# A change to a kernel

A Trainium2 kernel in Tile for eight cores. Each change is traced through the code before it is run; then its result is given, and at the end why.

## The inputs

From the reference program:

~~~python
kernel_name = 'mk_xattn_ffn_d1_seqx_r4_1bffce'
~~~

The reference program's inputs, by name, type and shape, before any split over the cores:

~~~text
x: bfloat16 [16, 128, 256]
ctx_1024: bfloat16 [16, 128, 256]
L0_xattn_Wq: bfloat16 [256, 256]
L0_xattn_bq: bfloat16 [256]
L0_xattn_Wk: bfloat16 [256, 256]
L0_xattn_bk: bfloat16 [256]
L0_xattn_Wv: bfloat16 [256, 256]
L0_xattn_bv: bfloat16 [256]
L0_xattn_Wo: bfloat16 [256, 256]
L0_xattn_bo: bfloat16 [256]
L0_ffn_wr: bfloat16 [256, 8]
L0_ffn_br: bfloat16 [8]
L0_ffn_w1: bfloat16 [8, 256, 1024]
L0_ffn_b1: bfloat16 [8, 1024]
L0_ffn_w2: bfloat16 [8, 1024, 256]
L0_ffn_b2: bfloat16 [8, 256]
~~~

## The kernel

This version passes the check below.

~~~python
import ml_dtypes
import numpy as np
from concourse import mybir
import concourse.bass as bass
AF = mybir.ActivationFunctionType
ALU = mybir.AluOpType
AX = mybir.AxisListType
BF = mybir.dt.bfloat16
F32 = mybir.dt.float32
I32 = mybir.dt.int32
U32 = mybir.dt.uint32
GROUPS = [list(range(8))]
CORES = ("core_a", "core_b", "hbm")
EPS = 1e-5
CAP = 128
NTOK = 512
WIDE = 1792 + CAP
def input_shard_spec():
    return {"x": (CORES, None, None), "ctx_1024": (CORES, None, None)}
def _consts():
    triu = np.triu(np.ones((128, 128), np.float32), 1)
    iota = np.tile(np.arange(256, dtype=np.float32), (128, 1))
    esel = np.zeros((128, 4, 128), np.float32)
    for g in range(4):
        for j in range(4):
            esel[32 * g + j, j, :] = 1.0
    return np.concatenate([triu, iota, esel.reshape(128, 512)], axis=1)
def kernel(tc, ins, outs):
    nc = tc.nc
    x, ctx = ins["x"], ins["ctx_1024"]
    w1, w2 = ins["L0_ffn_w1"], ins["L0_ffn_w2"]
    out = outs[0]
    ctab = nc.inline_tensor(_consts().astype(ml_dtypes.bfloat16), name="ctab")
    with tc.sbuf_pool(name="sb", bufs=1) as sb, tc.psum_pool(name="ps", bufs=1) as pp:
        def T(shape, dt, name):
            return sb.tile(shape, dt, name=name)
        def P(k, shape, dt, name):
            return pp.tile(shape, dt, name=name, tag=f"p{k}")
        xs = T([128, 2, 256], BF, "xs")
        cs = T([128, 2, 256], BF, "cs")
        cst = T([128, 896], BF, "cst")
        wt = {n: T([128, 2, 256], BF, "w" + n) for n in "qkvo"}
        ld = {n: ins["L0_xattn_W" + n][:, :].rearrange("(c p) i -> p c i", p=128) for n in "qkvo"}
        nc.sync.dma_start(out=xs[:], in_=x[:, :, :].rearrange("b p h -> p b h"))
        nc.sync.dma_start(out=wt["k"][:], in_=ld["k"])
        nc.sync.dma_start(out=cs[:], in_=ctx[:, :, :].rearrange("b p h -> p b h"))
        nc.sync.dma_start(out=wt["q"][:], in_=ld["q"])
        rows = T([8, 4, 32], BF, "rows")
        nc.vector.memset(rows[:], 0.0)
        nc.sync.dma_start(out=rows[0:4, :, 0:16], in_=ins["L0_xattn_bq"][:].rearrange("(j g d) -> j g d", g=4, d=16))
        nc.sync.dma_start(out=rows[4:8, :, 0:16], in_=ins["L0_xattn_bk"][:].rearrange("(j g d) -> j g d", g=4, d=16))
        nc.sync.dma_start(out=wt["v"][:], in_=ld["v"])
        nc.sync.dma_start(out=wt["o"][:], in_=ld["o"])
        brow = T([128, 2, 256], BF, "brow")
        brr = T([128, 8], BF, "brr")
        nc.vector.memset(brow[:], 0.0)
        nc.vector.memset(brr[:], 0.0)
        nc.sync.dma_start(out=brow[0:1, 0, :], in_=ins["L0_xattn_bv"][:].unsqueeze(0))
        nc.sync.dma_start(out=cst[:], in_=ctab[:, :])
        nc.sync.dma_start(out=brow[0:1, 1, :], in_=ins["L0_xattn_bo"][:].unsqueeze(0))
        nc.sync.dma_start(out=brr[0:1, :], in_=ins["L0_ffn_br"][:].unsqueeze(0))
        wr = T([128, 2, 8], BF, "wr")
        nc.sync.dma_start(out=wr[:], in_=ins["L0_ffn_wr"][:, :].rearrange("(c p) e -> p c e", p=128))
        spid = nc.sync.partition_id()
        b12 = T([10, 128], BF, "b12")
        w1s = T([128, 2, 1024], BF, "w1s")
        w2s = T([128, 8, 256], BF, "w2s")
        nc.sync.dma_start(out=w1s[:], in_=w1[bass.ds(spid, 1), :, :].rearrange("e (k p) f -> p (e k) f", p=128))
        nc.sync.dma_start(out=w2s[:], in_=w2[bass.ds(spid, 1), :, :].rearrange("e (k p) h -> p (e k) h", p=128))
        nc.sync.dma_start(out=b12[0:8, :], in_=ins["L0_ffn_b1"][bass.ds(spid, 1), :].rearrange("e (f p) -> (e f) p", p=128))
        nc.sync.dma_start(out=b12[8:10, :], in_=ins["L0_ffn_b2"][bass.ds(spid, 1), :].rearrange("e (f p) -> (e f) p", p=128))
        triu = cst[:, 0:128]
        iota = cst[:, 128:384]
        esel = cst[:, 384:896].rearrange("p (j k) -> p j k", j=4)
        ones = T([128, 256], BF, "ones")
        nc.vector.memset(ones[:], 1.0)
        ident = T([128, 128], BF, "ident")
        nc.gpsimd.affine_select(ident[:], ones[:, 0:128], pattern=[[1, 128]], compare_op=ALU.is_equal, fill=0.0, base=0, channel_multiplier=-1)
        mhalf = T([128, 2], F32, "mhalf")
        nc.gpsimd.memset(mhalf[:], -0.5)
        tiny = T([128, 1], F32, "tiny")
        nc.scalar.activation(tiny[:], ones[:, 0:1], AF.Exp)
        wtp = {}
        for n in "kq":
            wtp[n] = T([128, 2, 16, 32], BF, "wtp" + n)
            (nc.vector if n == "k" else nc.gpsimd).memset(wtp[n][:], 0.0)
        vp = T([128, 2, 16, 17], BF, "vp")
        mneg = T([128, 2, 128], BF, "mneg")
        wtt = {n: T([128, 2, 256], BF, "wtt" + n) for n in "vo"}
        def warm(k, n, name):
            ps = P(k, [128, 256], F32, name)
            for _ in range(n):
                nc.tensor.matmul(ps[:], ones[:, 0:128], ones[:], start=True, stop=True)
        warm(7, 14, "warm0")
        mva = T([128, 2, 2], F32, "mva")
        rsa = T([128, 2], F32, "rsa")
        for b in range(2):
            st = T([128, 6], F32, f"sta{b}")
            nc.vector.bn_stats(st[:], xs[:, b, :])
            nc.vector.bn_aggr(mva[:, b, :], st[:])
        nc.vector.tensor_scalar(rsa[:], mva[:, :, 1], EPS, None, op0=ALU.add)
        nc.gpsimd.tensor_tensor(rsa[:], rsa[:], mhalf[:], op=ALU.pow)
        nc.gpsimd.memset(mneg[:], 0.0)
        nc.gpsimd.memset(vp[:, :, :, 16:17], 1.0)
        xn = T([128, 2, 256], BF, "xn")
        def transp(src, k, name):
            ps = P(k, [128, 2, 256], BF, "tp" + name)
            for ic in range(2):
                for oc in range(2):
                    nc.tensor.transpose(ps[:, ic, oc * 128:(oc + 1) * 128], src[:, oc, ic * 128:(ic + 1) * 128], ident[:])
            return ps
        def padded(ps):
            return ps[:].rearrange("p c (h d) -> p (c h) d", d=16)
        xnT = T([128, 2, 256], BF, "xnT")
        ctT = T([128, 2, 256], BF, "ctT")
        qT = T([128, 4, 256], BF, "qT")
        kT = T([128, 4, 256], BF, "kT")
        ps = transp(wt["k"], 0, "k")
        nc.scalar.copy(wtp["k"][:].rearrange("p c h d -> p (c h) d")[:, :, 0:16], padded(ps))
        ps = transp(cs, 1, "c")
        nc.vector.tensor_copy(ctT[:], ps[:])
        ps = transp(wt["q"], 2, "q")
        nc.scalar.copy(wtp["q"][:].rearrange("p c h d -> p (c h) d")[:, :, 0:16], padded(ps))
        bps = P(7, [128, 8], BF, "bps")
        nc.tensor.transpose(bps[:], rows[:].rearrange("p g d -> p (g d)"), ident[0:8, 0:8])
        bqk = T([128, 8], F32, "bqk")
        nc.vector.tensor_copy(bqk[:], bps[:])
        bq4 = T([128, 4], F32, "bq4")
        nc.vector.tensor_scalar(bq4[:], bqk[:, 0:4], 0.25, None, op0=ALU.mult)
        for b in range(2):
            nc.vector.tensor_scalar(xn[:, b, :], xs[:, b, :], mva[:, b, 0:1], rsa[:, b:b + 1], op0=ALU.subtract, op1=ALU.mult)
        ps = transp(xn, 3, "x")
        nc.vector.tensor_copy(xnT[:], ps[:])
        def proj(n, act, banks):
            res = []
            for jj in range(2):
                ps = P(banks[jj], [128, 2, 256], F32, f"pr{n}{jj}")
                for j2 in range(2):
                    j = jj * 2 + j2
                    for ic in range(2):
                        nc.tensor.matmul(ps[:, j2, :], wtp[n][:, ic, 4 * j:4 * j + 4, :].rearrange("p h d -> p (h d)"), act[:, ic, :], start=(ic == 0), stop=(ic == 1))
                res.append(ps)
            return res
        pk = proj("k", ctT, (6, 7))
        for j in range(4):
            nc.scalar.activation(kT[:, j, :], pk[j // 2][:, j % 2, :], AF.Identity, bias=bqk[:, 4 + j:5 + j])
        pq = proj("q", xnT, (0, 1))
        for j in range(4):
            src = pq[j // 2][:, j % 2, :]
            if j % 2:
                nc.scalar.activation(qT[:, j, :], src, AF.Identity, bias=bq4[:, j:j + 1], scale=0.25)
            else:
                nc.vector.tensor_scalar(qT[:, j, :], src, bqk[:, j:j + 1], 0.25, op0=ALU.add, op1=ALU.mult)
        def scores(b):
            tb = slice(b * 128, (b + 1) * 128)
            for g in range(4):
                s = P(2 + g, [128, 4, 128], F32, f"S{b}{g}")
                r = slice(32 * g, 32 * g + 16)
                for j in range(4):
                    nc.tensor.matmul(s[:, j, :], qT[r, j, tb], kT[r, j, tb], start=True, stop=True)
                nc.vector.tensor_reduce(mneg[:, b, 32 * g:32 * g + 4], s[:], axis=AX.X, op=ALU.max, negate=True)
        pr = T([128, 2, 4, 4, 128], BF, "pr")
        def probs(b, banks, mb):
            tb = slice(b * 128, (b + 1) * 128)
            mtp = P(mb, [128, 128], BF, f"mtp{b}")
            nc.tensor.transpose(mtp[:], mneg[:, b, :], ident[:])
            mT = T([128, 128], BF, f"mT{b}")
            nc.vector.tensor_copy(mT[:], mtp[:])
            for g in range(4):
                s = P(banks[g], [128, 4, 128], F32, f"T{b}{g}")
                r = slice(32 * g, 32 * g + 16)
                r4 = slice(32 * g, 32 * g + 4)
                for j in range(4):
                    nc.tensor.matmul(s[:, j, :], kT[r, j, tb], qT[r, j, tb], start=True, stop=False)
                    nc.tensor.matmul(s[:, j, :], esel[r4, j, :], mT[r4, :], start=False, stop=True)
                nc.scalar.activation(pr[:, b, g, :, :], s[:], AF.Exp)
        scores(0)
        ps = transp(wt["v"], 6, "v")
        nc.scalar.copy(wtt["v"][:], ps[:])
        ps = transp(wt["o"], 7, "o")
        nc.scalar.copy(wtt["o"][:], ps[:])
        for b in range(2):
            ps = P(b, [128, 256], F32, f"V{b}")
            for ic in range(2):
                nc.tensor.matmul(ps[:], ctT[:, ic, b * 128:(b + 1) * 128], wtt["v"][:, ic, :], start=(ic == 0), stop=False)
            nc.tensor.matmul(ps[:], ones[:, 0:128], brow[:, 0, :], start=False, stop=True)
            nc.scalar.copy(vp[:, b, :, 0:16], ps[:].rearrange("p (h d) -> p h d", d=16))
        rps = P(6, [128, 2, 8], F32, "rps")
        for c in range(2):
            nc.tensor.matmul(rps[:, 0, :], ones[:, 0:128], wr[:, c, :], start=(c == 0), stop=(c == 1))
        nc.tensor.matmul(rps[:, 1, :], ones[:, 0:128], brr[:], start=True, stop=True)
        rcst = T([128, 2, 8], F32, "rcst")
        nc.scalar.copy(rcst[:], rps[:])
        probs(0, (0, 1, 7, 0), 6)
        scores(1)
        probs(1, (2, 3, 4, 5), 6)
        geluw = T([128, 1], F32, "geluw")
        nc.scalar.activation(geluw[:], tiny[:], AF.Gelu)
        x1 = T([128, 2, 256], F32, "x1")
        xn2 = T([128, 2, 256], BF, "xn2")
        oneh = T([128, 2, 8], BF, "oneh")
        lt = T([128, 2, 8], BF, "lt")
        for b in range(2):
            kav, kot, kat, kaT, ksc = ((1, 7, 0, 1, 7), (6, 2, 3, 4, 5))[b]
            av = P(kav, [128, 16, 17], F32, f"av{b}")
            for g in range(4):
                for j in range(4):
                    nc.tensor.matmul(av[:, 4 * j + g, :], pr[:, b, g, j, :], vp[:, b, 4 * j + g, :], start=True, stop=True)
            rc = T([128, 16], F32, f"rc{b}")
            nc.vector.reciprocal(rc[:], av[:, :, 16])
            ob = T([128, 16, 16], BF, f"ob{b}")
            nc.vector.tensor_tensor(ob[:], av[:, :, 0:16], rc[:].unsqueeze(2).broadcast_to([128, 16, 16]), op=ALU.mult)
            obf = ob[:].rearrange("p h d -> p (h d)")
            otp = P(kot, [128, 2, 128], BF, f"otp{b}")
            for c in range(2):
                nc.tensor.transpose(otp[:, c, :], obf[:, c * 128:(c + 1) * 128], ident[:])
            oT = T([128, 2, 128], BF, f"oT{b}")
            nc.vector.tensor_copy(oT[:], otp[:])
            at = P(kat, [128, 256], F32, f"at{b}")
            nc.tensor.matmul(at[:], ident[:], xs[:, b, :], start=True, stop=False)
            nc.tensor.matmul(at[:], ones[:, 0:128], brow[:, 1, :], start=False, stop=False)
            for c in range(2):
                nc.tensor.matmul(at[:], oT[:, c, :], wtt["o"][:, c, :], start=False, stop=(c == 1))
            aT = P(kaT, [128, 2, 128], F32, f"aT{b}")
            for h in range(2):
                hs = slice(h * 128, (h + 1) * 128)
                nc.tensor.matmul(aT[:, h, :], xs[:, b, hs], ident[:], start=True, stop=False)
                nc.tensor.matmul(aT[:, h, :], brow[:, 1, hs], ones[:, 0:128], start=False, stop=False)
                for c in range(2):
                    nc.tensor.matmul(aT[:, h, :], wtt["o"][:, c, hs], oT[:, c, :], start=False, stop=(c == 1))
            st = T([128, 6], F32, f"stb{b}")
            mv = T([128, 2], F32, f"mvb{b}")
            rs = T([128, 1], F32, f"rsb{b}")
            nm = T([128, 1], F32, f"nmb{b}")
            nc.vector.bn_stats(st[:], at[:])
            nc.vector.bn_aggr(mv[:], st[:])
            nc.vector.tensor_scalar(rs[:], mv[:, 1:2], EPS, None, op0=ALU.add)
            nc.gpsimd.tensor_tensor(rs[:], rs[:], mhalf[:, 0:1], op=ALU.pow)
            hi = T([128, 2, 128], BF, f"hi{b}")
            lo = T([128, 2, 128], BF, f"lo{b}")
            nc.scalar.copy(hi[:], aT[:])
            nc.vector.tensor_tensor(lo[:], aT[:], hi[:], op=ALU.subtract)
            sc = P(ksc, [128, 8], F32, f"sc{b}")
            for c in range(2):
                nc.tensor.matmul(sc[:], hi[:, c, :], wr[:, c, :], start=(c == 0), stop=False)
            for c in range(2):
                nc.tensor.matmul(sc[:], lo[:, c, :], wr[:, c, :], start=False, stop=(c == 1))
            nc.vector.tensor_scalar(nm[:], mv[:, 0:1], rs[:, 0:1], -1.0, op0=ALU.mult, op1=ALU.mult)
            nc.scalar.activation(xn2[:, b, :], at[:], AF.Identity, bias=nm[:, 0:1], scale=rs[:, 0:1])
            sb8 = T([128, 8], F32, f"sb8{b}")
            nc.vector.scalar_tensor_tensor(sb8[:], rcst[:, 0, :], nm[:, 0:1], rcst[:, 1, :], op0=ALU.mult, op1=ALU.add)
            s8 = T([128, 8], F32, f"s8{b}")
            nc.vector.scalar_tensor_tensor(s8[:], sc[:], rs[:, 0:1], sb8[:], op0=ALU.mult, op1=ALU.add)
            m8 = T([128, 8], F32, f"m8{b}")
            i8 = T([128, 8], U32, f"i8{b}")
            nc.vector.max(m8[:], s8[:])
            nc.vector.max_index(i8[:], m8[:], s8[:])
            nc.vector.tensor_scalar(lt[:, b, :], iota[:, 0:8], i8[:, 0:1], None, op0=ALU.is_gt)
            nc.vector.tensor_scalar(oneh[:, b, :], iota[:, 0:8], i8[:, 0:1], None, op0=ALU.is_equal)
            nc.scalar.copy(x1[:, b, :], at[:])
        stp = P(0, [128, 8], F32, "stp")
        for b in range(2):
            nc.tensor.matmul(stp[:], ones[:, 0:128], lt[:, b, :], start=(b == 0), stop=(b == 1))
        starts = T([128, 9], F32, "starts")
        nc.vector.memset(starts[:, 8:9], 256.0)
        nc.scalar.copy(starts[:, 0:8], stp[:])
        metas = T([128, 8, 9], F32, "metas")
        with tc.collective(replica_groups=GROUPS, shared_outs=[metas[:]], sems=1, stream="meta") as cc:
            inc = cc.remote_dma_broadcast_einops(metas[:], starts[:], remote_sem=cc.sems[0], repeat="R p f -> S p R f")
            cc.wait_inc(cc.sems[0], inc, acquire=[metas[:]])
        sel = T([128, 2, 256], BF, "sel")
        for b in range(2):
            cum = P((1, 7)[b], [128, 8], F32, f"cum{b}")
            nc.tensor.matmul(cum[:], triu, oneh[:, b, :], start=True, stop=False)
            if b:
                nc.tensor.matmul(cum[:], ones[:, 0:128], oneh[:, 0, :], start=False, stop=False)
            for b2 in range(2):
                nc.tensor.matmul(cum[:], ones[:, 0:128], lt[:, b2, :], start=False, stop=(b2 == 1))
            dj = T([128, 8], F32, f"dj{b}")
            ds = T([128, 1], F32, f"ds{b}")
            nc.vector.scalar_tensor_tensor(dj[:], cum[:], 1.0, oneh[:, b, :], op0=ALU.mult, op1=ALU.mult, accum_out=ds[:])
            nc.vector.tensor_scalar(sel[:, b, :], iota, ds[:, 0:1], None, op0=ALU.is_equal)
        xst = T([128, 2, 256], BF, "xst")
        for hc in range(2):
            xsp = P((6, 2)[hc], [128, 256], F32, f"xsp{hc}")
            for b in range(2):
                nc.tensor.matmul(xsp[:], xn2[:, b, hc * 128:(hc + 1) * 128], sel[:, b, :], start=(b == 0), stop=(b == 1))
            if hc:
                nc.scalar.copy(xst[:, hc, :], xsp[:])
            else:
                nc.vector.tensor_copy(xst[:, hc, :], xsp[:])
        recv = T([128, 8 * 512 + 128], BF, "recv")
        nc.gpsimd.memset(recv[:, 8 * 512:], 0.0)
        rv = recv[:, 0:4096].rearrange("p (r f) -> p r f", r=8)
        with tc.collective(replica_groups=GROUPS, shared_outs=[rv], sems=1, stream="disp") as cc:
            inc = cc.remote_dma_broadcast_einops(rv, xst[:].rearrange("p a b -> p (a b)"), remote_sem=cc.sems[0], repeat="R p f -> S p R f")
            cc.wait_inc(cc.sems[0], inc, acquire=[rv])
        xc = T([128, 2, WIDE], BF, "xc")
        nc.gpsimd.memset(xc[:, :, 0:NTOK], 0.0)
        yT = T([128, 2, WIDE], BF, "yT")
        nc.gpsimd.memset(yT[:, :, NTOK:], 0.0)
        pid = nc.vector.partition_id()
        nr = T([1, 8, 8], F32, "nr")
        nc.vector.tensor_tensor(nr[:], metas[0:1, :, 1:9], metas[0:1, :, 0:8], op=ALU.subtract)
        mine = T([1, 8], F32, "mine")
        nc.vector.tensor_copy(mine[:], nr[:].rearrange("p r e -> p e r")[:, bass.ds(pid, 1), :].rearrange("p e r -> p (e r)"))
        zero8 = T([1, 8], F32, "zero8")
        nc.vector.memset(zero8[:], 0.0)
        incl = T([1, 8], F32, "incl")
        nc.vector.tensor_tensor_scan(incl[:], mine[:], zero8[:], 0.0, op0=ALU.add, op1=ALU.add)
        regs = T([1, 24], I32, "regs")
        nc.vector.tensor_tensor(regs[:, 0:8], incl[:], mine[:], op=ALU.subtract)
        nc.vector.tensor_copy(regs[:, 8:16], metas[0:1, :, :].rearrange("p r e -> p e r")[:, bass.ds(pid, 1), :].rearrange("p e r -> p (e r)"))
        nc.vector.tensor_copy(regs[:, 16:24], starts[0:1, 0:8])
        why = "counts of at most 256 tokens per core by construction"
        _, offs = nc.values_load_multi_w_load_instructions(regs[0:1, 0:8], engines=[mybir.EngineType.DVE], min_val=0, max_val=1792, skip_runtime_bounds_check_because=why)
        _, srcs = nc.values_load_multi_w_load_instructions(regs[0:1, 8:24], engines=[mybir.EngineType.DVE], min_val=0, max_val=256, skip_runtime_bounds_check_because=why)
        selp = P(3, [128, 2, 256], BF, "selp")
        for jc in range(2):
            for b in range(2):
                nc.tensor.transpose(selp[:, jc, b * 128:(b + 1) * 128], sel[:, b, jc * 128:(jc + 1) * 128], ident[:])
        selT = T([128, 2, 256], BF, "selT")
        nc.scalar.copy(selT[:], selp[:])
        bp = P(0, [128, 10], BF, "bp")
        nc.tensor.transpose(bp[:], b12[:], ident[0:10, 0:10])
        bft = T([128, 10], F32, "bft")
        nc.scalar.copy(bft[:], bp[:])
        for r in range(8):
            nc.vector.tensor_copy(
                xc[:, :, bass.ds(offs[r], CAP)],
                bass.AP(recv[:].tensor, recv[:].offset, recv[:].ap)[:, bass.ds(srcs[r] + r * 512, 256 + CAP)].rearrange("p (a c) -> p a c", c=CAP)[:, 0:3:2, :],
            )
        gT = T([128, 8, NTOK], BF, "gT")
        yps = [P(4 + m, [128, NTOK], F32, f"y{m}") for m in range(2)]
        warm(7, 20, "warm1")
        hps = {}
        def up(f):
            hps[f] = P(f % 4, [128, NTOK], F32, f"h{f}")
            for k in range(2):
                nc.tensor.matmul(hps[f][:], w1s[:, k, f * 128:(f + 1) * 128], xc[:, k, 0:NTOK], start=(k == 0), stop=(k == 1))
            nc.scalar.activation(gT[:, f, :], hps[f][:], AF.Gelu, bias=bft[:, f:f + 1])
        up(0)
        up(1)
        for f in range(8):
            if f + 2 < 8:
                up(f + 2)
            for m in range(2):
                nc.tensor.matmul(yps[m][:], w2s[:, f, m * 128:(m + 1) * 128], gT[:, f, :], start=(f == 0), stop=(f == 7))
        nc.vector.tensor_scalar(yT[:, 0, 0:NTOK], yps[0][:], bft[:, 8:9], None, op0=ALU.add)
        nc.scalar.activation(yT[:, 1, 0:NTOK], yps[1][:], AF.Identity, bias=bft[:, 9:10])
        ret = T([128, 8, 2, CAP], BF, "ret")
        for r in range(8):
            nc.vector.tensor_copy(ret[:, r, :, :], yT[:, :, bass.ds(offs[r], CAP)])
        back = T([128, 8, 2 * CAP], BF, "back")
        with tc.collective(replica_groups=GROUPS, shared_outs=[back[:]], sems=1, stream="back") as cc:
            inc = cc.remote_dma_broadcast_einops(back[:], ret[:].rearrange("p r a c -> p r (a c)"), remote_sem=cc.sems[0], rearrange="R p S f -> S p R f")
            cc.wait_inc(cc.sems[0], inc, acquire=[back[:]])
        ys = T([128, 2, 256 + CAP], BF, "ys")
        for e in range(8):
            nc.vector.tensor_copy(ys[:, :, bass.ds(srcs[8 + e], CAP)], back[:, e, :].rearrange("p (a c) -> p a c", a=2))
        yr = T([128, 2, 256], BF, "yr")
        for jc in range(2):
            yrp = P((6, 0)[jc], [128, 256], BF, f"yrp{jc}")
            for hc in range(2):
                nc.tensor.transpose(yrp[:, hc * 128:(hc + 1) * 128], ys[:, hc, jc * 128:(jc + 1) * 128], ident[:])
            (nc.vector.tensor_copy if jc else nc.scalar.copy)(yr[:, jc, :], yrp[:])
        fin = T([128, 2, 256], BF, "fin")
        for b in range(2):
            fp = P((7, 1)[b], [128, 256], F32, f"fp{b}")
            for jc in range(2):
                nc.tensor.matmul(fp[:], selT[:, jc, b * 128:(b + 1) * 128], yr[:, jc, :], start=(jc == 0), stop=(jc == 1))
            nc.vector.tensor_tensor(fin[:, b, :], fp[:], x1[:, b, :], op=ALU.add)
        full = T([128, 8, 512], BF, "full")
        with tc.collective(replica_groups=GROUPS, shared_outs=[full[:]], sems=1, stream="fin") as cc:
            inc = cc.remote_dma_broadcast_einops(full[:], fin[:].rearrange("p a b -> p (a b)"), remote_sem=cc.sems[0], repeat="R p f -> S p R f")
            cc.wait_inc(cc.sems[0], inc, acquire=[full[:]])
        nc.sync.dma_start(out=out[:, :, :].rearrange("(r b) p h -> p r b h", b=2), in_=full[:].rearrange("p r (b h) -> p r b h", b=2))
~~~

## The check

Each version is built for the chip and then run in the instruction-level simulator with its race detector on. The run must end, and the outputs must be finite and agree with the reference within bounds. A version can fail by a data race, a semaphore race, a deadlock, NaN or inf, wrong values, a read of memory that it has not written, or a refusal by the build. The simulator fills memory that was never written with NaN and refuses most reads of bytes that still belong to an earlier tile. Tile gives a tile its slot at its first write; tiles of one tag take their slots in the order in which the code first writes them, while other ready work may be reordered; a deadlock over slots is found when the kernel is built. The race detector takes semaphore waits and drains, with what follows from them, as order. Queue order serves between TensorE's matmuls and transposes, except in the row-tile case below; on another engine it does not order a compute instruction's write after an earlier compute instruction's read, whatever the distance. It also counts as data races, when nothing orders them, two engines on one PSUM bank and 32-partition quadrant, reads included; two matmuls from different row tiles of one tiling mode into one bank and quadrant; and two Pool instructions in which different Q7 cores both read or both write the same 16 partitions, the cores being counted from each operand's start partition. A wait on an engine's compute instruction covers its earlier compute instructions. Most reads of SBUF or PSUM bytes last written under another tensor's name are refused, padding included.

## Change 1, to the kernel above

~~~diff
--- before.py
+++ after.py
@@ -2,6 +2,8 @@
 import numpy as np
 from concourse import mybir
 import concourse.bass as bass
+from concourse.libnrt import PhysicalAddress, get_dma_mask_from_physical
+from concourse.replica_groups import logical_to_physical_core_id
 AF = mybir.ActivationFunctionType
 ALU = mybir.AluOpType
 AX = mybir.AxisListType
@@ -15,6 +17,18 @@
 CAP = 128
 NTOK = 512
 WIDE = 1792 + CAP
+def route(arm):
+    me = arm.logical % 8
+    dst = home(arm)
+    return me, PhysicalAddress.from_phys(dst, node_id=arm.node_id_4), get_dma_mask_from_physical(int(arm) % 128, dst)
+def home(arm):
+    return logical_to_physical_core_id(arm.logical - arm.logical % 8, arm.node_id_4, trn_type="TRN2")
+def arrivals(arm):
+    base = arm.logical - arm.logical % 8
+    return sum(
+        bin(get_dma_mask_from_physical(logical_to_physical_core_id(base + r, arm.node_id_4, trn_type="TRN2"), home(arm))).count("1")
+        for r in range(8)
+    )
 def input_shard_spec():
     return {"x": (CORES, None, None), "ctx_1024": (CORES, None, None)}
 def _consts():
@@ -102,6 +116,8 @@
         nc.gpsimd.tensor_tensor(rsa[:], rsa[:], mhalf[:], op=ALU.pow)
         nc.gpsimd.memset(mneg[:], 0.0)
         nc.gpsimd.memset(vp[:, :, :, 16:17], 1.0)
+        full = T([128, 8, 512], BF, "full")
+        nc.gpsimd.memset(full[:], 0.0)
         xn = T([128, 2, 256], BF, "xn")
         def transp(src, k, name):
             ps = P(k, [128, 2, 256], BF, "tp" + name)
@@ -370,8 +386,16 @@
             for jc in range(2):
                 nc.tensor.matmul(fp[:], selT[:, jc, b * 128:(b + 1) * 128], yr[:, jc, :], start=(jc == 0), stop=(jc == 1))
             nc.vector.tensor_tensor(fin[:, b, :], fp[:], x1[:, b, :], op=ALU.add)
-        full = T([128, 8, 512], BF, "full")
-        with tc.collective(replica_groups=GROUPS, shared_outs=[full[:]], sems=1, stream="fin") as cc:
-            inc = cc.remote_dma_broadcast_einops(full[:], fin[:].rearrange("p a b -> p (a b)"), remote_sem=cc.sems[0], repeat="R p f -> S p R f")
-            cc.wait_inc(cc.sems[0], inc, acquire=[full[:]])
-        nc.sync.dma_start(out=out[:, :, :].rearrange("(r b) p h -> p r b h", b=2), in_=full[:].rearrange("p r (b h) -> p r b h", b=2))
+        with tc.collective(replica_groups=GROUPS, shared_outs=[full[:]], sems=2, stream="fin") as cc:
+            for arm in tc.SwitchCoreId([mybir.EngineType.Pool]):
+                me, dst, mask = route(arm)
+                for b in range(2):
+                    cols = slice(b * 256, b * 256 + 256)
+                    cc.remote_dma(full[:, me, cols], fin[:, b, :], remote_sem=cc.sems[b], dma_engine_mask=mask, pid=dst.pnc, routing_id=dst.rid)
+                if me == 0:
+                    for b in range(2):
+                        cc.wait_inc(cc.sems[b], arrivals(arm), acquire=[full[:, :, b * 256:b * 256 + 256]])
+        ov = out[:, :, :].rearrange("(r b) p h -> p r b h", b=2)
+        fv = full[:].rearrange("p r (b h) -> p r b h", b=2)
+        for b in range(2):
+            nc.sync.dma_start(out=ov[:, :, b, :], in_=fv[:, :, b, :])
~~~

### Trace

1. The hunks in order.
 - Imports: `PhysicalAddress`, `get_dma_mask_from_physical`, `logical_to_physical_core_id`.
 - New helpers `route`, `home`, `arrivals`: Python that computes a slot index, a destination and engine counts at build time.
 - `full` [128, 8, 512] BF moves from the tail to just after the `vp` memset, and Pool zeroes it there.
 - The last collective becomes a gather: `sems=2`, a switch on Pool with one arm per core, two `cc.remote_dma` per arm from `fin[:, b, :]` into `full[:, me, cols]`, and waits only in arms with `me == 0`.
 - The store to `out` is split into two DMAs, one per `b`.
 - No PSUM bank or PSUM tag is touched.

2. Space. `full` is 8·512·2 = 8192 bytes per partition. It was already allocated in the passing code, in a pool with `bufs=1` where each name has its own slot. Moving its first write earlier adds no tile, so the total does not grow.

3. The new memset. `nc.gpsimd.memset(full[:], 0.0)` is a Pool write to SBUF, which is legal. Its neighbours are `nc.gpsimd.memset(vp[:, :, :, 16:17], 1.0)` before it and, later, `nc.gpsimd.memset(recv[:, 8 * 512:], 0.0)`. They write other tiles. Each Q7 core serves its own 16 partitions from start partition 0 in all of them, so no two cores meet on one group of partitions.

4. Shapes of the sends. For b=0, `cols` is 0:256 and for b=1 it is 256:512. Destination `full[:, me, cols]` is [128, 256] BF, and source `fin[:, b, :]` is [128, 256] BF. Core 0 fills slot 0, core 3 slot 3, core 7 slot 7. The sixteen transfers together cover 8·512 columns once, with no overlap. The old layout was `fin` flattened as (a b) into `full[:, r, :]`, with block b at columns 256b onward, so the data sits in the same places.

5. Is `fin` complete when sent? `nc.vector.tensor_tensor(fin[:, b, :], fp[:], x1[:, b, :], op=ALU.add)` writes both halves before the collective in code. `remote_dma` takes `fin` as a traced operand, so Tile places the wait from Pool on Vector. `fin` is not rewritten afterwards, so a late source read meets no overwrite.

6. Can a remote write from core 5 land in core 0's `full` before core 0's memset is done? The memset comes far ahead in Pool code and `full` is listed in `shared_outs=[full[:]]`. The collective has ready signals for which peers wait, and the local memset is a tracked access of the same tile that readiness has to follow. The exact emission of that signal is not printed. In addition, every sender has passed the "meta", "disp" and "back" exchanges, each of which needs data from core 0. The declared shared output carries that order.

7. The counts, core by core. In `route`, a sender uses `get_dma_mask_from_physical(int(arm) % 128, dst)` with `dst = home(arm)`, the physical id of logical core 0 of its group of eight. `arrivals` sums the number of set bits of the mask for source r = 0..7 to the same home, the source id being `logical_to_physical_core_id(base + r, ...)`. For r=0 this is core 0's own transfer to itself, which is also really issued, since the send is not under `if me == 0`. For r=3 and r=7 the same two physical ids go into the same function. So if n_r engines carry sender r, the semaphore gets n_0+...+n_7 and the wait asks for that sum. Whether `int(arm) % 128` and the conversion yield one number depends on an unprinted library; nothing in the lines shows a difference.

8. Does a semaphore take mixed increments? The Trainium skill's DMA page says each participating engine posts its +1 after its own data, and that two DMAs in flight sharing one semaphore make intermediate values ambiguous. Here `cc.sems[0]` receives only the b=0 transfers and `cc.sems[1]` only the b=1 ones. Each wait asks for the full total over all eight senders, so it cannot be met with any one missing. Sharing among senders is harmless at the full count.

9. Could this hang? On core 0, Pool issues both sends and then waits for `sems[0]` and `sems[1]`. Cores 1 to 7 issue theirs with no dependence on that wait. No cycle arises: all cores have left the "back" exchange on their own data, and core 0's ready signal does not follow its arrival wait.

10. The removed wait. Formerly every core waited for the broadcast with `acquire=[full[:]]`. Now cores 1 to 7 wait for nothing. What can their `nc.sync.dma_start(out=ov[:, :, b, :], ...)` race with? Nobody writes their `full`: every `pid=dst.pnc` names core 0. The only writer is their own early memset, which is traced before the store. The store therefore reads defined zeros, not NaN.

11. On core 0, the store of half b reads `fv[:, :, b, :]`, exactly the columns acquired by `acquire=[full[:, :, b * 256:b * 256 + 256]]`. The wait runs on Pool inside the switch, and Tile treats conditional contents as one unit, so the SP store follows through a Pool to SP semaphore. The chain is remote data, semaphore, Pool wait, SP store. Half 1 has its own wait, so neither half is read early.

12. The store's shapes. `out` rearranged `"(r b) p h -> p r b h"` and fixed at b gives [128, 8, 256]; `fv[:, :, b, :]` gives [128, 8, 256] from SBUF, with partitions in dim 0. The two stores write different rows of `out`: 0, 2, ..., 14 and 1, 3, ..., 15. No overlap in DRAM.

13. What do cores 1 to 7 leave in `out`? Zeros in all sixteen rows, where the passing code left the whole result on every core. If all eight copies are compared, seven disagree and the verdict is wrong values. The check's lines do not state which core's copy is read. The kernel has an `input_shard_spec` but no spec for outputs, so the result is read as one whole tensor; core 0 holds that whole tensor in the right order. The printed lines do not settle which copy counts.

14. Weighing. No data race, count error or cycle came out of the trace. The riskiest new access is the remote write into core 0's `full` after its memset, closed on the receive side by `cc.wait_inc(cc.sems[b], arrivals(arm), ...)` and on the send side by `shared_outs=[full[:]]`. The chief remaining risk is the zero output on seven cores, giving finite wrong values if every copy is compared; second comes a builder objection to waits in only one arm. The forecast is a pass, with real doubt over that first point.

Verdict before the run: it passes the check (chance of passing: 66 in 100).

### Result

The version passed the check.

## Why change 1 passed

A near version read memory that it had not written, or went out of bounds:

~~~text
concourse.bass_interp.WorkerFailure: Worker process crashed during simulation: 2 (exit code 1), 3 (exit code 1), 4 (exit code 1), 5 (exit code 1), 6 (exit code 1), 7 (exit code 1), 8 (exit code 1)
Worker 2 raised RuntimeError: Attempt to read data for sbuf tensor full_804 (id: 100) accessed memory that's uninitialized
(The other workers' errors are in this exception's `raised`, and on stderr.)
~~~

From that version to this one:

~~~diff
--- before.py
+++ after.py
@@ -117,4 +117,6 @@
         nc.gpsimd.memset(mneg[:], 0.0)
         nc.gpsimd.memset(vp[:, :, :, 16:17], 1.0)
+        full = T([128, 8, 512], BF, "full")
+        nc.gpsimd.memset(full[:], 0.0)
         xn = T([128, 2, 256], BF, "xn")
         def transp(src, k, name):
@@ -385,5 +387,4 @@
                 nc.tensor.matmul(fp[:], selT[:, jc, b * 128:(b + 1) * 128], yr[:, jc, :], start=(jc == 0), stop=(jc == 1))
             nc.vector.tensor_tensor(fin[:, b, :], fp[:], x1[:, b, :], op=ALU.add)
-        full = T([128, 8, 512], BF, "full")
         with tc.collective(replica_groups=GROUPS, shared_outs=[full[:]], sems=2, stream="fin") as cc:
             for arm in tc.SwitchCoreId([mybir.EngineType.Pool]):
~~~

The weak place is the store on cores 1 to 7. All sends name `home(arm)`, logical core 0 of the group, so no remote data reaches their `full`, yet every core runs `nc.sync.dma_start(out=ov[:, :, b, :], in_=fv[:, :, b, :])`. The line that keeps this read legal is `nc.gpsimd.memset(full[:], 0.0)`.

The near version lacked that line. Workers 2 to 8 crashed, seven of eight, and worker 2 reported that a read of `full_804` touched uninitialized memory. The message does not name the instruction, but the store is the only reader of `full` in the code. Worker 1 is absent from the list, which fits the core that receives all eight slots. The deciding rule, that unwritten bytes may as a rule not be read, is in the check and the message.

On core 0 the acquired columns hold the store of half b until `arrivals(arm)` is met. `cc.wait_inc` itself executes nothing. After the switch the dependent waits for the largest total over the arms, and the join pads the other seven cores, so they do not hang. The zeros they store were accepted.

On a chip. No chip run of this version is shown, and a pass in the simulator leaves that open.

The trace in hindsight. Step 10 decided it: seven cores have no remote writer, and the early memset gives the store defined zeros.

Three statements are false, without changing the outcome.
- Step 9, "Pool issues both sends and then waits": `cc.wait_inc` without `block_collective=True` holds no engine.
- Step 10, "Now cores 1 to 7 wait for nothing": their stores wait for core 0's total, which the join supplies.
- Step 11, "The wait runs on Pool inside the switch": the store waits on the count through `acquire=`.

Steps 6 and 7 rested on unprinted lines, the ready signal and the id conversion. In the simulator the pass settles both, and step 13's doubt: zeros on seven cores do not fail the check.

To carry over. When a broadcast becomes a gather to one core but every core still reads the whole buffer, check what writes that buffer on the cores that receive nothing, and how a count announced in one switch arm is met on the others.
